# A change to a kernel

A Trainium2 kernel in raw Bass. Each change is traced through the code before it is run; then its result is given, and at the end why.

## The inputs

The reference program's inputs, by name, type and shape:

~~~text
L0_attn_x: float32 [1, 2048, 128]
L0_attn_ln1_w: float32 [128]
L0_attn_mu_r: float32 [128]
L0_attn_mu_k: float32 [128]
L0_attn_mu_v: float32 [128]
L0_attn_mu_w: float32 [128]
L0_attn_mu_g: float32 [128]
L0_attn_Wr: float32 [128, 128]
L0_attn_Wk: float32 [128, 128]
L0_attn_Wv: float32 [128, 128]
L0_attn_Wg: float32 [128, 128]
L0_attn_Wo: float32 [128, 128]
L0_attn_w0: float32 [128]
L0_attn_wA: float32 [128, 64]
L0_attn_wB: float32 [64, 128]
L0_attn_u: float32 [16, 8]
L0_attn_gn_w: float32 [16, 8]
L0_attn_gn_b: float32 [16, 8]
L0_attn_ln2_w: float32 [128]
L0_attn_ffn_w1: float32 [128, 512]
L0_attn_ffn_w2: float32 [512, 128]
L0_ffn_w_switch: float32 [128, 8]
L0_ffn_b_switch: float32 [8]
L0_ffn_w1: float32 [8, 128, 512]
L0_ffn_b1: float32 [8, 512]
L0_ffn_w2: float32 [8, 512, 128]
L0_ffn_b2: float32 [8, 128]
L0_c: float32 [1, 128]
L0_wmod: float32 [128, 768]
L1_attn_in_proj_w: float32 [512, 128]
L1_attn_conv_w: float32 [256, 1, 4]
L1_attn_conv_b: float32 [256]
L1_attn_x_proj_w: float32 [296, 256]
L1_attn_dt_proj_w: float32 [256, 8]
L1_attn_dt_proj_b: float32 [256]
L1_attn_A_log: float32 [256, 16]
L1_attn_D_param: float32 [256]
L1_attn_out_proj_w: float32 [128, 256]
L1_ffn_gate_w: float32 [16, 128]
L1_ffn_expert_bias: float32 [16]
L1_ffn_w_gate: float32 [16, 128, 128]
L1_ffn_w_up: float32 [16, 128, 128]
L1_ffn_w_down: float32 [16, 128, 128]
L1_ffn_shared_gate_w: float32 [128, 128]
L1_ffn_shared_up_w: float32 [128, 128]
L1_ffn_shared_down_w: float32 [128, 128]
L1_c: float32 [1, 128]
L1_wmod: float32 [128, 768]
~~~

## The kernel

This version passes the check below. Parts that the changes do not touch are left out, as marked.

~~~python
import itertools
from contextlib import ExitStack
import concourse.bass as bass
from concourse import mybir
P = 128
T = 2048
N = 512
NCH = T // N
WD_AT = 38600
ARENA_W = WD_AT + 3 * 17 * P
NT = T // P
H, DK = 16, 8
# ... lines 13 to 19 left out
NS = 16
DI = 2
KC = 4
DTR = 8
E1, TOPK = 16, 8
NQ = NCH * NS
TURNS = NCH * (E1 + 1)
LAG = 4
LAST = NCH - 1
SIDE_STEPS = {"y_copy": ["y_copy_0", "y_copy_1"], "gated": ["gated_0", "gated_1"], "rsF": ["lnF", "rsF"], "turned": ["g_turned"]}
def chain(engine, names, first=NS):
    return [((i + 1) * first + at, name, i) for i in range(LAST) for at, name in names if (engine, name, i) not in (("pe", "g_router", 1), ("act", "g_act", 1))]
def by_turn(*parts):
    table = {}
    for q, name, i in sorted(itertools.chain(*parts), key=lambda item: item[0]):
        table.setdefault(q, []).append((name, i))
    return table
SIDE_AT = {
    "pe": by_turn(chain("pe", [(5, "m_half"), (6, "m_out"), (7, "centre_x"), (8, "centreF"), (9, "varF"), (13, "g_router")]),
                  [(18, "Du0", 1), (19, "Du1", 1), (34, "Du0", 2), (50, "Du0", LAST), (51, "Du1", LAST)],
                  [(62, "g_router", 1), (45, "g_turn", 0), (NQ + 9, "g_turn", 1), (NQ + 15, "g_turn", 2), (NQ + 28, "g_turn", LAST)],
                  [(NQ + 8, "m_half", LAST), (NQ + 8, "m_out", LAST), (NQ + 11, "centreF", LAST), (NQ + 13, "varF", LAST), (NQ + 17, "g_router", LAST)]),
    "act": by_turn(chain("act", [(2, "y_copy"), (6, "gam"), (7, "sqF"), (9, "rsF"), (11, "modF"), (12, "g_act"), (12, "x_hi")]),
                   [(63, "g_act", 1), (46, "turned", 0), (NQ + 10, "turned", 1), (NQ + 16, "turned", 2), (NQ + 29, "turned", LAST)],
                   [(NQ + 11, "sqF", LAST), (NQ + 14, "rsF", LAST), (NQ + 16, "modF", LAST), (NQ + 18, "g_act", LAST), (NQ + 19, "x_hi", LAST)]),
    "dve": by_turn(chain("dve", [(10, "normF")]), [(NQ + 5, "gated", LAST), (NQ + 9, "x_mamba", LAST), (NQ + 15, "normF", LAST)],
                   [(start + k // pace, f"gating{k}", i) for i, (start, pace) in enumerate(((28, 1), (NQ + 1, 4), (NQ + 6, 1), (NQ + 20, 1))) for k in range(4)]),
    "pool": by_turn(chain("pool", [(1, "gated"), (7, "x_mamba"), (12, "x_lo")]), [(NQ + 20, "x_lo", LAST)]),
}
def side_names(name, i):
    if name.startswith("gating"):
        return G_LAST if name[-1] == "0" and i == LAST else G_STEPS[int(name[-1])]
    if name == "g_act" and i < LAST:
# ... lines 53 to 69 left out
STEP_POOL = {4: ("dtg_0", 1), 6: ("dtg_1", 1), 8: ("du_0", 1), 10: ("du_1", 1), 12: ("z0_full", 2), 14: ("z1_full", 2), 15: ("z0_full", 3), 16: ("z1_full", 3),
             17: ("dtg_0", 2), 20: ("dtg_1", 2), 21: ("du_0", 2), 24: ("du_1", 2), 25: ("z0_full", 1), 28: ("z1_full", 1),
             29: ("dtg_0", 3), 32: ("dtg_1", 3), 36: ("du_0", 3), 40: ("du_1", 3)}
# ... lines 73 to 75 left out
VEC = ["ln1_w", "mu_r", "mu_k", "mu_v", "mu_w", "mu_g", "w0", "u", "gn_w", "gn_b", "ln2_w",
       "c0", "c1", "b_rows", "eps5", "eps6", "two", "one", "x_low", "x_sign", "w_low", "w_sign",
       "dt_b0", "dt_b1", "D0", "D1", "cb0", "cb1"] + [f"cw{c}_{j}" for c in range(DI) for j in range(KC)] + \
    [f"A{c}_{n}" for c in range(DI) for n in range(NS)]
CORE = {"centre": P, "mean": P, "eye": P}
CST = {"head_sum": P, "gn_mean": P, "gn_centre": P, "reduce": 2 * 32, "spread": DK * P}
CSTB = {"iota": E0 * CAP, "tri": P, "ones": P, "rank": NT * E0, "seg": NT * E0, "iota_p": E0, "b_switch": NT * E0,
        "w_switch": E0, "b1": E0 * NF, "b2": E0 * P}
WC = {"diag": DI * P, "in": 2 * DI * P, "xp": DI * (DI * P + 3 * 2 * NS + 3 * DTR), "dtp": DI * P, "out": DI * P, "gate": E1, "g_bias": NT // NCH * E1}
BC3 = 3 * 2 * NS
XPW = DI * P + 3 * 2 * NS + 3 * DTR
DT3 = slice(BC3, BC3 + 3 * DTR)
# ... lines 88 to 113 left out
def one(*steps):
    return [(s, 0) for s in steps]
def sequences():
# ... lines 117 to 123 left out
    add(pe, ln_pe, one("mod0", "mod1"), rm_pe, *(each_chunk(s) for s in ["k", "v", "lora_a", "r"]), one("lora_b"))
    add(act, one("c_exp"), ln_act, rm_act[:3], rm_act[NCH:NCH + 2], rm_act[3:4], rm_act[NCH + 2:], one("spread_r"),
        *(each_chunk(s) for s in ["k_copy", "v_copy", "lora_tanh"]),
        one("v_hi"), [("v_hi", 1), ("r_copy", 0), ("v_hi", 2), ("r_copy", 1), ("v_hi", 3), ("r_copy", 2), ("r_copy", 3)], each_chunk("w_exp", "decay"))
    add(dve, one("c_one", "c_recip", "c_silu", "normA"), [("normA", 1)], one("mod_copy", "mod_ca", "modA"), [("modA", 1), ("normA", 2), ("modA", 2), ("normA", 3), ("modA", 3)],
        one("mod_copy1", "mod_ca1", "mod_sign", "mod_sign2", "mod_abs", "mod_floor", "mod_gate"),
        *([("normB", i)] + ([("xx", i - 1)] if i else []) for i in range(NCH)), [("xx", NCH - 1)],
        *(each_chunk(s) for s in ["mix_k", "mix_v", "mix_w", "mix_r", "mix_g", "ruk"]), one("s_zero"))
    add(pool, one("h1_zero"))
    add(pool, each_chunk("v_lo"))
    dve.append(("kv0", 0))
    kv_name = lambda q: (f"kv{ORDER[q % DK]}", q // DK)
    for q in range(KV_AHEAD):
        if kv_aside(q):
            pool.append(kv_name(q))
    for q in range(NR + LAG_R - 1):
        i, k = divmod(q, DK)
        if q < NR:
            pe.append((f"spread{ORDER[k]}", i))
            if q < LAST:
                pe.append(("lora_b", q + 1))
            if 0 <= q - GATE_COLUMN < NCH:
                pe += [("g", q - GATE_COLUMN), ("head_ruk", q - GATE_COLUMN)]
            if k == 0:
                act.append(("decay_bank", i))
            if kv_aside(q):
                act.append((f"spread_copy{ORDER[k]}", i))
            if 0 <= q - GATE_COLUMN < NCH:
                act.append(("g_silu", q - GATE_COLUMN))
            if 0 <= q - GN_COLUMN < NCH:
                act += [("gn_b_gate", q - GN_COLUMN), ("gn_w_gate", q - GN_COLUMN)]
            if q + 1 < NR and not kv_aside(q + 1):
                dve.append(kv_name(q + 1))
            dve.append((f"scan{ORDER[k]}", i))
            if 0 <= q - BONUS_COLUMN < NCH:
                dve.append(("bonus", q - BONUS_COLUMN))
            pool.append((f"prod{ORDER[k]}", i))
            if kv_aside(q + KV_AHEAD):
                pool.append(kv_name(q + KV_AHEAD))
            if i and k == DK - 1:
                dve.append(("o", i - 1))
# ... lines 165 to 171 left out
    add(pe, [("gn_var", 2), ("gn_centred", 3), ("wo_b", 0), ("gn_var", 3), ("wo", 0)], wo(1), one("msC"), wo(2), [("wo_b", 3), ("msC", 1), ("wo", 3), ("msC", 2), ("msC", 3)])
    add(act, *(gn_rs(i) for i in range(NCH)), one("sqC"), rs_c(0), [("sqC", 1)], rs_c(1), [("sqC", 2), ("sqC", 3)], rs_c(2), rs_c(3))
    add(dve, gn_norm(0), [("gn_scaled", 1), ("o", LAST), ("gn_err", 1), ("gn_norm", 1)], gn_norm(2), one("x1"), gn_norm(3), [("x1", 1)], norm_c(0), [("x1", 2), ("x1", 3)],
        *(norm_c(i) for i in range(1, NCH)))
    add(pool, one("gn_gate", "f_w_hi"), [("gn_gate", 1), ("gn_gate", 2)], one("f_w_lo"), [("gn_gate", 3)])
    add(pool, each_chunk("f_x_lo"))
    ln_pe, ln_act, ln_dve = layernorm("D")
    for i in range(NCH + 1):
        if i < NCH:
            pe += [(f"up{f}", i) for f in range(NF)] + ([("centreD", i - 2)] if i >= 2 else [])
            act += [(s, i) for s in ("gelu0", "gelu1", "f_hi0", "gelu2", "f_hi1", "gelu3", "f_hi2", "f_hi3")]
            if i >= 2:
                act.append(("sqD", i - 2))
            pool += [("f_lo0", i), ("f_lo2", i)]
            dve.append(("f_lo1", i))
        if i == NCH:
            pe.append(("varD", 0))
        if i:
            pe += [(f"down{f}", i - 1) for f in range(NF)]
            dve += [("ffn_sum", i - 1)] + ([("f_lo3", i)] if i == LAST else []) + [("x_attn", i - 1)]
# ... lines 192 to 194 left out
    add(pe, one("router"), [("h_turn", t) for t in range(NT // 2)], one("prefix", "totals"), [("h_turn", t) for t in range(NT // 2, NT)], one("slot_turn"),
        [("dispatch", t) for t in range(SCALE_AT)], one("scale_turn"), [("dispatch", t) for t in range(SCALE_AT, NT)], [("e_up", 0), ("e_up", 1)])
    ln_rs = lambda i: [("lnD", i), ("rsD", i)]
    add(act, ln_rs(0), ln_rs(1), [("sqD", 2), ("sqD", 3)], ln_rs(2), ln_rs(3), [("h_turned", 0), ("h_turned", 1)], one("r_exp"),
        [("h_turned", 2), ("h_turned", 3)], one("slot_row", "scale_row", "buf0"), [("e_relu", 1)])
    add(dve, ln_dve, one(*R_STEPS[:8]), [("h_turned_lo", 0)], one(*R_STEPS[8:]))
    for t in range(NT):
        if t % 4 == 2 and t < NT - 4:
            dve.append(("h_turned_lo", t // 4 + 1))
        dve.append(("onehot", t))
        if t in SCALE_STEPS:
            dve.append((SCALE_STEPS[t], 0))
    add(dve, one("buf1"), [("e_relu", 0)])
# ... lines 208 to 213 left out
    places = lambda i: [(f"place{e}", i) for e in range(E0)]
    xb, z = (lambda i: [("xb0", i), ("xb1", i)]), (lambda i: [("z0", i), ("z1", i)])
    sums = lambda i: [("moe_sum", i), ("moe_scaled", i)]
    conv = lambda c, i: [(f"conv{c}_{j}", i) for j in range(KC - 1)]
    ln_rs, xb_copy = (lambda i: [("lnE", i), ("rsE", i)]), (lambda i: [("xb0_copy", i), ("xb0_scaled", i), ("xb1_copy", i), ("xb1_scaled", i)])
    u, z_silu, dt = (lambda i: [("u0", i), ("u1", i)]), (lambda i: [("z0_silu", i), ("z1_silu", i)]), (lambda i: [("dt0", i), ("dt1", i)])
    raw, sp = (lambda i: [("bc_hi", i), ("dt_hi", i)]), (lambda i: [("sp_0", i), ("sp_1", i)])
    add(pe, [(f"combine{j}", 0) for j in range(E0 - 2, E0)], combine(1), [("centreE", 0)], combine(2), [("varE", 0), ("centreE", 1)], combine(3), [("varE", 1)], xb(0),
        [("centreE", 2), ("varE", 2)], xb(1), [("centreE", 3), ("varE", 3)], xb(2), xb(3),
        [("bc", 0), ("gate0", 0), ("bc", 1), ("gate1", 0), ("z0", 0), ("bc", 2), ("z1", 0)], dt(0), [("bc", 3)], dt(1), dt(2), dt(3))
    add(act, one("a_exp"), [("sqE", 0)], ln_rs(0), [("sqE", 1), ("modE", 0)], ln_rs(1), xb_copy(0), [("sqE", 2), ("modE", 1)], ln_rs(2), xb_copy(1), [("sqE", 3), ("modE", 2)], ln_rs(3),
        [("modE", 3)], u(0), one("dt_w_hi"), xb_copy(2), raw(0), u(1), xb_copy(3), [("gate0_tanh", 0)], raw(1), u(2), [("gate1_tanh", 0), ("z0_silu", 0)], raw(2),
        [("z1_silu", 0)], u(3), one("bc_mid"), sp(0), sp(1), sp(2), sp(3))
# ... lines 227 to 234 stand in the diff
            engines[engine].extend((step, j) for step in side_names(name, j))
    def y_names(q):
        j, y = divmod(q - LAG, NS)
        return ([("Du1", 2)] if (j, y) == (2, 0) else []) + [(f"y{y}_{c}", j) for c in range(DI)]
    for q in range(NQ + TURNS + LAG_E):
        i, n = divmod(q, NS)
        m = q - NQ
        mi, e = divmod(m, E1 + 1)
        if q < NQ:
            decs = [(f"dec{n}_0", i), (f"dec{n}_1", i)]
# ... lines 245 to 251 stand in the diff
                pe += [("Du0", 0), ("Du1", 0)]
        else:
            side_add("pe", q)
            if 0 < m < TURNS:
                pe += ([(f"hg{e}", mi)] if m > 1 else []) + [(f"hu{e}", mi)]
        if m == 0:
            pe += [("hg0", 0)] + y_names(q) + [("hg1", 0)] + y_names(q + 1) + [("hu0", 0)]
        elif LAG <= q < NQ + LAG - 1:
            pe += y_names(q + (m > 0))
        if m >= LAG_E:
            pe.append((f"hd{(m - LAG_E) % (E1 + 1)}", (m - LAG_E) // (E1 + 1)))
        if LAG <= q and q in GATE_PE:
            pe += GATE_PE[q]
# ... lines 265 to 270 left out
        if q in SPLIT_AT:
            act.append(("w_hi", SPLIT_AT[q]))
            pool.append(("w_lo", SPLIT_AT[q]))
        if 0 <= m < TURNS:
            act.append((f"silu{e}", mi))
        if 1 <= m <= TURNS:
            act.append((f"h_hi{(m - 1) % (E1 + 1)}", (m - 1) // (E1 + 1)))
        if q + 1 < NQ:
            dve.append((f"dbu{(q + 1) % NS}", (q + 1) // NS))
        if q < NQ:
            dve += [(f"st{n}_0", i), (f"st{n}_1", i)]
            pool += [(f"sc{n}_0", i), (f"sc{n}_1", i)]
            if q in STEP_POOL:
                pool.append(STEP_POOL[q])
            if q in LO_AT:
                pool.append(("bc_lo", LO_AT[q]))
            if n % CARRY_TURNS == CARRY_TURNS - 1:
                pool.append((f"carry{n // CARRY_TURNS}", i))
        side_add("dve", q)
        side_add("pool", q)
        if 0 <= m < TURNS:
            dve += [(f"hh{e}", mi)] + ([(f"hw{e}", mi)] if e < E1 else [])
            pool.append((f"h_lo{e}", mi))
            if mi and e == LAG_E + 1:
                dve.append(("x_out", mi - 1))
    dve.append(("x_out", NCH - 1))
# ... lines 297 to 305 left out
def build(nc, X_in, vec_in, core_in, cst_in, wA_in, wmod_in, cstB_in, wB1_in, wB2_in, wC_in, sel_in, wD_in, out):
# ... lines 307 to 321 left out
    with ctx:
# ... lines 323 to 341 left out
        def upto(step, i=0):
            engine, n = count[step, i]
            return finished[engine], n
        def done(step, i=0):
            engine, n = count[step, i]
            assert order[engine].pop(0) == (step, i), (step, i)
            return finished[engine], 1
        def turn(step, q):
            return upto(step.format(q % NS), q // NS)
# ... lines 351 to 358 left out
        core = sb("core", [P, core_n])
# ... lines 360 to 362 left out
        sel = sb("sel", [96, NS, P], bf16)
        BC = sb("bc", [96, T], bf16)
        CARRY = sb("carry", [P, DI * NS])
        ABASE = sb("abase", [P, DI * NS])
# ... lines 367 to 372 left out
        ps = ctx.enter_context(nc.psum_tensor("ps", [P, 8 * N], f32))
        def col(name):
            k = VEC.index(name)
            return vec[:, k:k + 1]
# ... lines 377 to 395 left out
        S = area(0, DK * SV).rearrange("p (v t) -> p v t", v=DK)
# ... lines 397 to 452 left out
        ring = lambda buf, s: buf.rearrange("p (s t) -> p s t", s=s)
        CBR = ring(area(at, C_RING * N), C_RING)
        DBU = ring(area(at + C_RING * N, DBU_RING * N), DBU_RING)
        assert at + (C_RING + DBU_RING) * N <= WD_AT
        WM = 3 * (E1 + 1)
        whi_at = ST_RING * N
        prc_at = whi_at + WM * P
        raw_at = prc_at + PR_RING * N
        assert raw_at + 2 * WD_STEP * P <= wide_at
        PRC = ring(area(prc_at, PR_RING * N), PR_RING)
        WRAW = ring(area(raw_at, 2 * WD_STEP * P), 2)
        R1 = area(place_at[0], T)
        DT_HI, DT_X, DT_WHI, DT_W = (over_arena(name, at_k, n, f32r)[DT3] for name, at_k, n in
                                     (("dt_hi", place_at[0], T), ("dt_x", wide_at + 4 * DI * T + C_RING * N, T), ("dt_w_hi", 2780, DI * P), ("dt_w", WD_AT + 3 * T, DI * P)))
        SPR0 = area(te_at, DI * N).rearrange("p (c t) -> p c t", c=DI)
        def step_size(c, i):
            return SPR0[:, c, :] if i == 0 else ch(DU[:, c, :], i)
        HD, TF = Z[:, 0, :], Z[:, 1, :]
        x_parts = over_arena("x_parts", wide_at, 2 * T, f32r).rearrange("p (s t) -> p s t", s=2)
        w_parts = [w.rearrange("p (k m) -> p k m", k=WM) for w in (over_arena("w_hi", whi_at, WM * P, f32r), wd_flat)]
        at = 16400 + 2 * DI * T
        HWP = over_arena("h_parts", at, 8 * N, f32r).rearrange("p (s r t) -> p s r t", s=2, r=4)
        at += DI * T
        HH, HW, SG = (ring(area(at + k * H_RING * N, n * N), n) for k, n in enumerate((H_RING, H_RING, 2)))
        assert at + (2 * H_RING + 2) * N <= wide_at + 4 * DI * T
        wd_part = lambda k: slice(k * WD_STEP, min((k + 1) * WD_STEP, WM))
        part_of = lambda k: k // WD_STEP
        raw_part = lambda k: WRAW[:, k % 2, 0:(wd_part(k).stop - wd_part(k).start) * P].rearrange("p (k m) -> p k m", m=P)
        DIAG = lambda c: WC_("diag")[:, c * P:(c + 1) * P]
        GAM = lambda i: ch(DTG[:, 0, :], i)
        WEIGHT = lambda i: TF[:, i * N + 128:i * N + 192]
        LEFT = lambda i: TF[:, i * N + 192:i * N + 256]
        INVERSE = lambda i: TF[:, i * N + 256:i * N + 260]
# ... lines 486 to 495 left out
        def ch(buf, i, off=0):
            return buf[:, i * N + off:(i + 1) * N + off]
        def half(h, i, rows=P):
            return ps[0:rows, (4 * h + i) * N:(4 * h + i + 1) * N]
        def bank(b, lo=0, hi=P):
            return ps[lo:hi, b * N:(b + 1) * N]
# ... lines 502 to 506 left out
        def expert_b1(e, f):
            a = cb_at["b1"][0] + e * NF + f
            return cstB[:, a:a + 1]
        @block.sync
        def _(sp):
# ... lines 512 to 520 left out
            sp.dma_start(sel[:], sel_in).then_inc(wc_loaded, 16)
# ... lines 522 to 532 left out
            def keep_c_rows(i):
                sp.wait_ge(*upto("bc_r1", i))
                sp.dma_start(c_rows[i * NS:(i + 1) * NS, :], ch(R1, i)[NS:2 * NS]).then_inc(c_rows_kept, 16)
            def c_row(q):
                i = q // NS
                if q % NS == 0:
                    sp.wait_ge(c_rows_kept, 16 * (i + 1))
                if q >= C_RING:
                    sp.wait_ge(*turn("sc{}_1", q - C_RING))
# ... lines 542 to 561 left out
            def weight_row(i, e):
# ... lines 563 to 569 left out
                elif r == 3:
                    sp.wait_ge(*upto(f"sc{NS - 1}_1", NCH - 1))
# ... lines 572 to 582 left out
        def _(pe):
# ... lines 584 to 625 left out
            def gn_var(i):
                pe.wait_ge(*upto("gn_sq", i))
                pe.wait_ge(*(column("scan{}", (2 * DK - 1) if i == 0 else NR - 1) if i % 2 == 0 else upto("o", LAST - 1 + i // 2)))
# ... lines 629 to 643 left out
            for q in range(NR + LAG_R - 1):
                i, v = q // DK, ORDER[q % DK]
                if q < NR:
# ... lines 647 to 652 left out
                    if q < LAST:
# ... lines 654 to 696 left out
            for i in range(NCH + 1):
# ... lines 698 to 705 left out
                if i == 1:
                    pe.wait_ge(*upto("f_x_hi", LAST))
# ... lines 708 to 808 left out
            def x_proj(out, i, col0, rows, cs=range(DI)):
                for c in cs:
                    b = c * XPW + col0
                    last = mm(out, WC_("xp")[:, b:b + rows], ch(U[:, c, :], i), start=(c == 0), stop=(c == DI - 1))
                return last
            def bc(i):
                pe.wait_ge(*upto("u1", i))
                x_proj(half(1, i, DT3.stop), i, DI * P, DT3.stop).then_inc(*done("bc", i))
            def z(c):
                a = wc_at["in"][0] + (DI + c) * P
                pe.wait_ge(*upto(f"gate{c}_tanh", 0))
                mm(half(c, 0), wC[:, a:a + P], ch(HC, 0), start=True, stop=True).then_inc(*done(f"z{c}", 0))
            def dt(i):
                pe.wait_ge(*upto("dt_parts", i))
                for c in range(DI):
                    if i == 0:
                        pe.wait_ge(*upto(f"z{c}_silu", 0))
                    mm(half(c, i), DT_W[:, c * P:(c + 1) * P], ch(DT_X, i), start=True, stop=True).then_inc(*done(f"dt{c}", i))
            bc(0)
            x_proj(half(0, 0), 0, 0, P).then_inc(*done("gate0", 0))
            bc(1)
            pe.wait_ge(*upto("dt_parts", 0))
            x_proj(half(1, 0), 0, P, P).then_inc(*done("gate1", 0))
            z(0)
            bc(2)
            z(1)
            dt(0)
            bc(3)
            dt(1)
            dt(2)
            dt(3)
            halves = [item for items in GATE_PE.values() for item in items if item[0][-1] == "a"]
            def gates(q):
                for step, i in GATE_PE.get(q, ()):
                    if step[0] == "z":
                        c = int(step[1])
                        pe.wait_ge(*upto(f"gate{c}_tanh", NCH - 1))
                        if i != 2:
                            pe.wait_ge(*upto(f"z{c}_half", {3: 2, 1: 3}[i]))
                        a = wc_at["in"][0] + DI * P
                        mm(bank(2 + c), wC[:, a + c * P:a + (c + 1) * P], ch(HC, i), start=True, stop=True).then_inc(*done(step, i))
                        continue
                    c = int(step[4])
                    split = (f"gate{c}a", i) in halves
                    cs = range(DI) if not split else range(1) if step[-1] == "a" else range(1, DI)
                    if 0 in cs:
                        pe.wait_ge(*(upto(f"gate{c}_tanh", i - 1) if i > 1 else upto("sp_0", 2 + c)))
                    x_proj(bank(2 + c), i, c * P, P, cs).then_inc(*done(step, i))
            def d_u(c, i):
                if i == 0:
                    pe.wait_ge(*upto("sp_0", c))
                elif i == 1:
                    pe.wait_ge(*upto(f"z{c}_half", 1))
                elif i == 2:
                    pe.wait_ge(*(upto("g_w", 0) if c else upto("lnF", 0)))
                else:
                    pe.wait_ge(*(upto("normF", 1) if c else upto("g_turned", 0)))
                mm(bank(c + 2 * (i % 2)), DIAG(c), ch(U[:, c, :], i), start=True, stop=False).then_inc(*done(f"Du{c}", i))
            def y_sum(q):
                i, n = divmod(q, NS)
                if n == 0 and i == 2:
                    d_u(1, 2)
                for c in range(DI):
                    pe.wait_ge(*upto(f"sc{n}_{c}", i))
                    mm(bank(c + 2 * (i % 2)), CORE_("eye"), PRC[:, (2 * q + c) % PR_RING, :], start=False, stop=(n == NS - 1)).then_inc(*done(f"y{n}_{c}", i))
            def m_half(i):
                out_product(0, i, "m_half")
            def m_out(i):
# ... lines 877 to 884 left out
            def centre_f(i):
                b = bank(2 * (i % 2) + 1)
                if i < LAST:
# ... lines 888 to 903 left out
            def g_turn(i):
# ... lines 905 to 907 left out
                elif i == 1:
                    pe.wait_ge(*upto("gated_1", LAST))
# ... lines 910 to 926 left out
            def down(m):
                i, e = divmod(m, E1 + 1)
                if e == 0:
                    pe.wait_ge(*(upto("x_out", i - 2) if i >= 2 else upto("lnF", LAST) if i else upto("g_w", 1)))
                pe.wait_ge(*upto(f"h_hi{e}", i))
                product(bank(hd_bank(i)), 3 * e + 2, [HWP[:, p, m % 4, :] for p in range(2)], (f"h_lo{e}", i),
                        start=(e == 0), stop=(e == E1)).then_inc(*done(f"hd{e}", i))
            def gate_product(m):
                i, e = divmod(m, E1 + 1)
                pe.wait_ge(*upto("x_lo", i))
                if i == 0:
                    pe.wait_ge(*upto("w_lo", part_of(3 * e + 2)))
                if m < 2:
                    pe.wait_ge(*turn("dbu{}", NQ - 2 + m))
                else:
                    pe.wait_ge(*expert("silu{}", m - 2))
                product(bank(4 + m % 2), 3 * e, [ch(x_parts[:, p, :], i) for p in range(2)], None).then_inc(*done(f"hg{e}", i))
            def up_product(m):
# ... lines 945 to 958 stand in the diff
                if q == 0:
                    d_u(0, 0)
                    d_u(1, 0)
                side_work(q)
            side_work(NQ)
            gate_product(0)
            y_sum(NQ - LAG)
            gate_product(1)
            y_sum(NQ - LAG + 1)
            up_product(0)
            for m in range(1, TURNS + LAG_E):
                side_work(NQ + m)
                if 1 < m < TURNS:
                    gate_product(m)
# ... lines 973 to 979 left out
        def _(act):
# ... lines 981 to 988 left out
            def rsqrt_of(k, h, buf, eps, waits, i):
                for w in waits:
                    act.wait_ge(*upto(w, i))
                A(ch(buf, i), half(h, i), ACT.Ln, bias=eps).then_inc(*done(f"ln{k}", i))
# ... lines 993 to 1006 left out
            rsqrt("A", 1, T1, col("eps5"), ["varA"])
            for i in range(NCH - 1):
                square_of("sqB", ch(HLN, i), T2, ["modA"], i)
            rsqrt_of("B", 0, T2, col("eps6"), ["msB"], 0)
            square_of("sqB", ch(HLN, LAST), T2, ["modA"], LAST)
            for i in range(1, NCH):
                rsqrt_of("B", 0, T2, col("eps6"), ["msB"], i)
# ... lines 1014 to 1020 left out
            def gn_gates(i):
# ... lines 1022 to 1024 left out
                A(ch(V, i), ch(G, i), ACT.Copy, scale=col("gn_b")).then_inc(*done("gn_b_gate", i))
                act.wait_ge(*upto("gn_b_gate", i))
                A(ch(G, i), ch(G, i), ACT.Copy, scale=col("gn_w")).then_inc(*done("gn_w_gate", i))
# ... lines 1028 to 1041 left out
            for i in range(NCH):
                act.wait_ge(*upto("lora_b", i))
                A(ch(DEC, i), half(0, i), ACT.Exp, bias=col("w0")).then_inc(*done("w_exp", i))
# ... lines 1045 to 1069 left out
            def gn_rsqrt(i):
                square_of("gn_sq", half(1, i), T1, ["gn_centred"], i)
                act.wait_ge(*upto("gn_var", i))
                A(ch(T1, i), bank(VAR_BANK[i]), ACT.Ln, bias=col("eps5")).then_inc(*done("gn_ln", i))
# ... lines 1074 to 1079 left out
            def rsqrt_c(i):
                b = bank(VAR_BANK[i])
                act.wait_ge(*upto("msC", i))
                A(b, b, ACT.Ln, bias=col("eps6")).then_inc(*done("lnC", i))
# ... lines 1084 to 1115 left out
            rsqrt_of("D", 1, TB, col("eps5"), ["varD"], 0)
            rsqrt_of("D", 1, TB, col("eps5"), ["varD"], 1)
            square_of("sqD", half(0, 2), TB, ["centreD"], 2)
            square_of("sqD", half(0, 3), TB, ["centreD"], 3)
            for i in range(2, NCH):
                rsqrt_of("D", 1, TB, col("eps5"), ["varD"], i)
# ... lines 1122 to 1136 left out
            def e_relu(e):
# ... lines 1138 to 1140 left out
                for f in range(NF):
                    last = A(HS[:, e % 2, f, :], bank(6 + e % 2)[:, f * P:(f + 1) * P], ACT.Relu, bias=expert_b1(e, f))
# ... lines 1143 to 1149 left out
            def stats_e(i):
                square_of("sqE", half(1, i), TE, ["centreE"], i)
                rsqrt_of("E", 0, TE, col("eps5"), ["varE"], i)
            def xb_copy(i):
                for c in range(DI):
                    act.wait_ge(*upto(f"xb{c}", i))
                    A(XBP[:, c, i * N + 3:(i + 1) * N + 3], half(1 - c, i), ACT.Copy).then_inc(*done(f"xb{c}_copy", i))
                    A(half(1 - c, i), half(1 - c, i), ACT.Identity, scale=col(f"cw{c}_{KC - 1}"), bias=col(f"cb{c}")).then_inc(*done(f"xb{c}_scaled", i))
            def mod_e(i):
                act.wait_ge(*upto("normE", i))
                A(ch(HC, i), ch(HC, i), ACT.Identity, scale=modcol(1, CA), bias=modcol(1, SA)).then_inc(*done("modE", i))
            a0 = VEC.index("A0_0")
            A(ABASE[:], vec[:, a0:a0 + DI * NS], ACT.Exp).then_inc(*done("a_exp"))
            square_of("sqE", half(1, 0), TE, ["centreE"], 0)
            for i in range(NCH):
                rsqrt_of("E", 0, TE, col("eps5"), ["varE"], i)
# ... lines 1166 to 1173 left out
            def proj_out(i):
                act.wait_ge(*upto("bc", i))
                A(ch(BC, i), half(1, i, BC3), ACT.Copy, scale=col("b_rows")[0:BC3]).then_inc(*done("bc_hi", i))
                A(ch(DT_HI, i), half(1, i)[DT3], ACT.Copy, scale=col("x_sign")[DT3]).then_inc(*done("dt_hi", i))
            def u(i):
                for c in range(DI):
                    act.wait_ge(*upto(f"conv{c}_{KC - 2}", i))
                    A(ch(U[:, c, :], i), half(1 - c, i), ACT.Silu).then_inc(*done(f"u{c}", i))
            def z_silu(c):
                act.wait_ge(*upto(f"z{c}", 0))
                A(ch(Z[:, c, :], 0), half(c, 0), ACT.Silu).then_inc(*done(f"z{c}_silu", 0))
            def bc_mid(i):
                act.wait_ge(*upto("bc_r1", i))
                A(ch(BC, i)[0:64], ch(R1, i)[0:64], ACT.Copy).then_inc(*done("bc_mid", i))
            def gate_tanh(c, i):
                act.wait_ge(*upto(f"gate{c}", i))
                A(ch(DTG[:, c, :], i), half(c, 0) if i == 0 else bank(2 + c), ACT.Tanh, scale=0.5).then_inc(*done(f"gate{c}_tanh", i))
                if i:
                    act.wait_ge(*upto(f"gate{c}_tanh", i))
                    A(ch(DTG[:, c, :], i), ch(DTG[:, c, :], i), ACT.Identity, bias=col("two")).then_inc(*done(f"gate{c}_two", i))
            def softplus(i):
                for c in range(DI):
                    act.wait_ge(*upto(f"dt{c}", i))
                    A(step_size(c, i), half(c, i), ACT.Softplus, bias=col(f"dt_b{c}")).then_inc(*done(f"sp_{c}", i))
            def z_parts(c, i):
                act.wait_ge(*upto(f"z{c}", i))
                A(ZT[c, i], bank(2 + c), ACT.Tanh, scale=0.5).then_inc(*done(f"z{c}_tanh", i))
                A(ch(Z[:, c, :], i), bank(2 + c), ACT.Copy, scale=0.5).then_inc(*done(f"z{c}_half", i))
                act.wait_ge(*upto(f"z{c}_tanh", i))
                A(ZT[c, i], ZT[c, i], ACT.Identity, bias=col("one")).then_inc(*done(f"z{c}_one", i))
            u(0)
            act.wait_ge(wc_loaded, 32)
            A(DT_WHI, WC_("dtp")[DT3], ACT.Copy, scale=col("w_sign")[DT3]).then_inc(*done("dt_w_hi"))
            xb_copy(2)
            proj_out(0)
            u(1)
            xb_copy(3)
            gate_tanh(0, 0)
            proj_out(1)
            u(2)
            gate_tanh(1, 0)
# ... lines 1215 to 1226 left out
            def rs_f(i):
# ... lines 1228 to 1230 left out
                A(ch(TF, i), bank(2 * (i % 2)), ACT.Ln, bias=col("eps5")).then_inc(*done("lnF", i))
# ... lines 1232 to 1235 left out
            def y_copy(i):
                for c in range(DI):
                    act.wait_ge(*upto(f"y{NS - 1}_{c}", i))
# ... lines 1239 to 1242 left out
            def mod_f(i):
                act.wait_ge(*upto("normF", i))
                A(ch(HD, i), ch(HD, i), ACT.Identity, scale=modcol(1, CB), bias=modcol(1, SB_)).then_inc(*done("modF", i))
            def g_act(i):
                act.wait_ge(*upto("g_router", i))
                if i < LAST:
                    A(scores(i, 0), scores(i, 1), ACT.Exp, scale=-1.0).then_inc(*done("g_act", i))
                    act.wait_ge(*upto("g_act", i))
                    A(scores(i, 1), scores(i, 0), ACT.Identity, bias=col("one")).then_inc(*done("g_one", i))
                else:
                    A(scores(i, 0), scores(i, 1), ACT.Tanh, scale=0.5).then_inc(*done("g_act", i))
            def x_hi(i):
                act.wait_ge(*upto("modF", i))
                A(ch(x_parts[:, 0, :], i), ch(HD, i), ACT.Copy).then_inc(*done("x_hi", i))
            act.wait_ge(*upto("a_neg"))
            def decays(q):
                i, n = divmod(q, NS)
                if q == 0:
                    act.wait_ge(*upto("sp_1", LAST))
                for c in range(DI):
                    if q:
                        act.wait_ge(*turn(f"st{{}}_{c}", q - 1))
                    if n == 0:
                        act.wait_ge(*upto(f"dtg_{c}", i))
                    A(bank(6 + c), ch(DTG[:, c, :], i), ACT.Exp,
                      scale=ABASE[:, c * NS + n:c * NS + n + 1]).then_inc(*done(f"dec{n}_{c}", i))
                if q in MID_AT:
                    bc_mid(MID_AT[q])
            def split(k):
                act.wait_ge(wd_loaded[k], 16)
                if k == 0:
                    act.wait_ge(*upto("bc_lo", LAST))
                A(w_parts[0][:, wd_part(k), :], raw_part(k), ACT.Copy).then_inc(*done("w_hi", k))
            def turned(i):
                act.wait_ge(*upto("g_turn", i))
                if i:
                    act.wait_ge(*upto(f"y{NS - 1}_1", NCH - 1))
# ... lines 1280 to 1293 left out
            def h_hi(q):
                i, e = divmod(q, E1 + 1)
# ... lines 1296 to 1299 left out
            for q in range(TURNS):
                i, e = divmod(q, E1 + 1)
# ... lines 1302 to 1310 left out
        def _(dve):
            tt, ts, stt = nc.vector.tensor_tensor, nc.vector.tensor_scalar, nc.vector.scalar_tensor_tensor
            red = nc.vector.tensor_reduce
            dve.wait_ge(*upto("c_exp"))
            ts(mtmp[:, 2:4], mtmp[:, 0:2], 1.0, None, ALU.add).then_inc(*done("c_one"))
# ... lines 1316 to 1319 left out
            def norm_of(k, h, dst, buf, layer, scale, shift, i):
# ... lines 1321 to 1323 left out
                ts(ch(dst, i), ch(dst, i), modcol(layer, scale), modcol(layer, shift), ALU.mult, ALU.add).then_inc(*done(f"mod{k}", i))
# ... lines 1325 to 1330 left out
            def mod_a(i):
                dve.wait_ge(*upto("normA", i))
                ts(ch(HLN, i), ch(HLN, i), modcol(0, CA), modcol(0, SA), ALU.mult, ALU.add).then_inc(*done("modA", i))
            m3 = mod[:].rearrange("p (k s) -> p k s", s=3)
            g3, a3, s3 = (mtmp[:, 8 + 4 * k:12 + 4 * k] for k in range(3))
            def mod_of(layer, copied, plus_one):
# ... lines 1337 to 1339 left out
                ts(m3[:, 2 * layer:2 * layer + 2, 1], m3[:, 2 * layer:2 * layer + 2, 1], 1.0, None, ALU.add).then_inc(*done(plus_one))
# ... lines 1341 to 1350 left out
            ts(g3, m3[:, :, 2], 0.0, None, ALU.is_ge).then_inc(*done("mod_sign"))
            dve.wait_ge(*upto("mod_sign"))
            ts(s3, g3, 2.0, -1.0, ALU.mult, ALU.add).then_inc(*done("mod_sign2"))
            stt(a3, m3[:, :, 2], -1.0, m3[:, :, 2], ALU.mult, ALU.max).then_inc(*done("mod_abs"))
            dve.wait_ge(*upto("mod_abs"))
            ts(a3, a3, GATE_FLOOR, None, ALU.max).then_inc(*done("mod_floor"))
# ... lines 1357 to 1360 left out
            def norm_b(i):
                dve.wait_ge(*upto("rsB", i))
                stt(ch(H1, i, 1), ch(HLN, i), col("ln1_w"), ch(T2, i), ALU.mult, ALU.mult).then_inc(*done("normB", i))
# ... lines 1364 to 1370 left out
            xx(LAST)
            def mix(step, mu, dst, waits):
                for i in range(NCH):
# ... lines 1374 to 1376 left out
                    stt(ch(dst, i), ch(XX, i), col(mu), ch(H1, i, 1), ALU.mult, ALU.add).then_inc(*done(step, i))
# ... lines 1378 to 1382 left out
            for i in range(NCH):
                dve.wait_ge(*upto("r_copy", i))
                dve.wait_ge(*upto("lora_a", i))
                stt(ch(M2, i), ch(R, i), col("u"), ch(K, i), ALU.mult, ALU.mult).then_inc(*done("ruk", i))
# ... lines 1387 to 1389 left out
            dve.wait_ge(*upto("mix_g", LAST))
# ... lines 1391 to 1427 left out
            def norm_c(i):
                b = bank(VAR_BANK[i])
                dve.wait_ge(*upto("rsC", i))
                stt(ch(M0, i), ch(HLN, i), col("ln2_w"), b, ALU.mult, ALU.mult).then_inc(*done("normC", i))
                stt(ch(f_x_parts[:, 0, :], i), ch(HLN, i), col("ln2_w"), b, ALU.mult, ALU.mult).then_inc(*done("f_x_hi", i))
# ... lines 1433 to 1435 left out
            o(LAST)
# ... lines 1437 to 1453 left out
            for i in range(NCH + 1):
                if i < NCH:
                    f_lo(1, i)
                if i:
# ... lines 1458 to 1460 left out
                    if i == LAST:
# ... lines 1462 to 1486 left out
            step("r_base", ts, BASE, BEST, -float(CAP), float(E0 * CAP), ALU.mult, ALU.add)
# ... lines 1488 to 1511 left out
            for t in range(NT):
# ... lines 1513 to 1516 left out
                ts(OH1[:, t % 2, :], CB_("iota"), SLOT[:, t:t + 1], None, ALU.is_equal).then_inc(*done("onehot", t))
# ... lines 1518 to 1521 left out
            def e_relu(e):
# ... lines 1523 to 1525 left out
                for f in range(NF):
                    last = ts(HS[:, e % 2, f, :], bank(6 + e % 2)[:, f * P:(f + 1) * P], expert_b1(e, f), 0.0, ALU.add, ALU.max)
                last.then_inc(*done("e_relu", e))
            def place(e, i):
# ... lines 1530 to 1532 left out
                ts(place_of(i)[:, e, :], ch(SLB, i), CB_("iota_p")[:, e:e + 1], None, ALU.is_equal).then_inc(*done(f"place{e}", i))
# ... lines 1534 to 1559 left out
            def bc_r1(i):
                dve.wait_ge(*upto("bc_hi", i))
                tt(ch(R1, i)[0:BC3], half(1, i, BC3), ch(BC, i), ALU.subtract).then_inc(*done("bc_r1", i))
            def dt_parts(i):
                dve.wait_ge(*upto("dt_hi", i))
                stt(ch(DT_X, i), half(1, i)[DT3], col("x_low")[DT3], ch(DT_HI, i), ALU.mult, ALU.subtract).then_inc(*done("dt_parts", i))
            def rest(i):
                bc_r1(i)
                dt_parts(i)
            def conv(c, i):
                dve.wait_ge(*upto(f"xb{c}_scaled", i))
                for j in range(KC - 1):
                    if j:
                        dve.wait_ge(*upto(f"conv{c}_{j - 1}", i))
                    stt(half(1 - c, i), XBP[:, c, i * N + j:(i + 1) * N + j], col(f"cw{c}_{j}"), half(1 - c, i),
                        ALU.mult, ALU.add).then_inc(*done(f"conv{c}_{j}", i))
# ... lines 1576 to 1589 left out
            conv(0, 0)
            norm_e(2)
            conv(1, 0)
            norm_e(3)
            conv(0, 1)
            conv(1, 1)
            dve.wait_ge(*upto("dt_w_hi"))
            stt(DT_W, WC_("dtp")[DT3], col("w_low")[DT3], DT_WHI, ALU.mult, ALU.subtract).then_inc(*done("dt_w"))
            conv(0, 2)
            rest(0)
            conv(1, 2)
            conv(0, 3)
            rest(1)
            conv(1, 3)
            dve.wait_ge(*upto("a_exp"))
            ts(ABASE[:], ABASE[:], -0.5, None, ALU.mult).then_inc(*done("a_neg"))
# ... lines 1606 to 1613 stand in the diff
                dve.wait_ge(*upto(f"sp_{c}", 0))
                stt(ch(DTG[:, c, :], 0), ch(DTG[:, c, :], 0), 2.0, step_size(c, 0), ALU.add, ALU.mult).then_inc(*done(f"dtg_{c}", 0))
            def dbu(q):
                i, n = divmod(q, NS)
                dve.wait_ge(*upto(f"b{n}", i))
                if n == 0:
                    dve.wait_ge(*upto("du_1", i))
                if q >= DBU_RING // DI:
                    dve.wait_ge(*turn("st{}_1", q - DBU_RING // DI))
                a = (DI * q) % DBU_RING
                tt(DBU[:, a:a + DI, :], bank(4 + q % 2).unsqueeze(1).to_broadcast([P, DI, N]), DU[:, :, i * N:(i + 1) * N],
                   ALU.mult).then_inc(*done(f"dbu{n}", i))
            def x_mamba(i):
                dve.wait_ge(*upto("m_out", i))
                stt(ch(X, i), bank(2 * (i % 2)), modcol(1, GA), ch(X, i), ALU.mult, ALU.add).then_inc(*done("x_mamba", i))
            def norm_f(i):
                dve.wait_ge(*upto("rsF", i))
                tt(ch(HD, i), bank(2 * (i % 2) + 1), ch(TF, i), ALU.mult).then_inc(*done("normF", i))
            def gated(i):
                for c in range(DI):
# ... lines 1634 to 1639 stand in the diff
                    k = 2 * n + c
                    dve.wait_ge(*upto(f"dec{n}_{c}", i))
                    dve.wait_ge(*upto(f"dbu{n}", i))
                    if q >= ST_RING // DI:
                        dve.wait_ge(*carried(q - ST_RING // DI))
                    nc.vector.tensor_tensor_scan(ST[:, k % ST_RING, :], bank(6 + c), DBU[:, (2 * q + c) % DBU_RING, :], CARRY[:, k:k + 1],
                                                 ALU.mult, ALU.add).then_inc(*done(f"st{n}_{c}", i))
            def carried(q):
                i, n = divmod(q, NS)
                return upto(f"carry{n // CARRY_TURNS}", i)
            scores3 = lambda i, k: scores(i, k).rearrange("p (t e) -> p t e", e=E1)
            best8 = lambda i: TF[:, i * N + 264:i * N + 296].rearrange("p (t k) -> p t k", k=8)
            def gate_score(i):
                if i < LAST:
                    dve.wait_ge(*upto("g_one", i))
                    nc.vector.reciprocal(scores(i, 0), scores(i, 1)).then_inc(*done("g_score", i))
                else:
                    dve.wait_ge(*upto("g_act", i))
                    ts(scores(i, 0), scores(i, 0), 0.5, 0.5, ALU.mult, ALU.add).then_inc(*done("g_half", i))
            def gate_top(i):
                dve.wait_ge(*upto("g_score" if i < LAST else "g_half", i))
# ... lines 1661 to 1683 left out
            for q in range(NQ):
                if q + 1 < NQ:
                    dbu(q + 1)
# ... lines 1687 to 1692 left out
            for q in range(TURNS):
                i, e = divmod(q, E1 + 1)
# ... lines 1695 to 1711 left out
        def _(pool):
# ... lines 1713 to 1760 left out
            def bc_lo(i):
                pool.wait_ge(*upto("bc_mid", i))
                nc.gpsimd.tensor_tensor(ch(BC, i)[0:32], ch(R1, i)[0:32], ch(BC, i)[0:32], ALU.subtract).then_inc(*done("bc_lo", i))
            def dtg(c, i):
                pool.wait_ge(*upto(f"gate{c}_two", i))
                mul(ch(DTG[:, c, :], i), ch(DTG[:, c, :], i), step_size(c, i)).then_inc(*done(f"dtg_{c}", i))
            def du(c, i):
                pool.wait_ge(*upto(f"sp_{c}", i))
                if i:
                    pool.wait_ge(*upto(f"dtg_{c}", i))
                mul(ch(DU[:, c, :], i), ch(U[:, c, :], i), step_size(c, i)).then_inc(*done(f"du_{c}", i))
# ... lines 1772 to 1784 left out
            def times_c(q):
                i, n = divmod(q, NS)
                for c in range(DI):
                    pool.wait_ge(*upto(f"st{n}_{c}", i))
                    pool.wait_ge(c_loaded[q % C_RING], 16 * (q // C_RING + 1))
                    if q >= LAG:
                        pool.wait_ge(*turn(f"y{{}}_{c}", q - LAG))
# ... lines 1792 to 1799 left out
            def carry(q):
                i, n = divmod(q, NS)
# ... lines 1802 to 1822 left out
            for q in range(TURNS):
                i, e = divmod(q, E1 + 1)
# ... lines 1825 to 1831 left out
def kernel(**inputs):
# ... lines 1833 to 1840 left out
    vecs = dict(L0, u=L0["u"].reshape(-1), gn_w=by_value(L0["gn_w"].reshape(-1), 0), gn_b=by_value(L0["gn_b"].reshape(-1), 0),
                c0=a["L0_c"][0], c1=a["L1_c"][0], eps5=np.full(P, 1e-5, np.float32), eps6=np.full(P, 1e-6, np.float32), two=np.full(P, 2, np.float32), one=np.full(P, 1, np.float32))
# ... lines 1843 to 1854 left out
    dt_c, bc_c, gate_c = xp[:, :, :DTR], xp[:, :, DTR:DTR + 2 * NS], xp[:, :, DTR + 2 * NS:]
# ... lines 1856 to 1866 left out
    for c in range(DI):
        part = slice(c * P, (c + 1) * P)
        vecs.update({f"dt_b{c}": M["dt_proj_b"][part], f"D{c}": M["D_param"][part], f"cb{c}": M["conv_b"][part]})
        vecs.update({f"cw{c}_{j}": M["conv_w"][part, 0, j] for j in range(KC)})
        vecs.update({f"A{c}_{n}": M["A_log"][part, n] for n in range(NS)})
    vecs["b_rows"] = (np.arange(P) // NS % 2 == 0).astype(np.float32)
    for name, part in ("x", 1), ("w", 2):
        low = (np.arange(P) - BC3) // DTR == part
# ... lines 1875 to 1890 left out
    core = np.concatenate([c[n].astype(np.float32) for n in CORE], 1)
# ... lines 1892 to 1894 left out
    c = {"iota": row(1 + np.arange(E0 * CAP)), "tri": np.triu(np.ones((P, P))) - 1, "ones": np.ones((P, P)),
         "rank": row(np.tile(E0 - experts, NT)), "seg": row(np.tile(np.arange(NT) > 0, E0)),
         "iota_p": slots, "b_switch": row(np.tile(F0["b_switch"], NT)), "w_switch": F0["w_switch"],
         "b1": F0["b1"].reshape(E0, NF, P).transpose(2, 0, 1).reshape(P, -1), "b2": row(F0["b2"].reshape(-1))}
    cstB = np.concatenate([c[n].astype(np.float32) for n in CSTB], 1)
    bf = mybir.dt.np(mybir.dt.bfloat16)
    sel = np.zeros((3, 2 * NS, NS, P), np.float32)
    sel[:, np.arange(NS), np.arange(NS)] = 1
    sel = sel.reshape(96, NS, P).astype(bf)
    nc = bacc.Bacc("TRN2", target_bir_lowering=False, num_devices=1)
    arrays = {"x": x, "vec": vec, "core": core, "cst": cst, "wA": wA, "wmod": wmod, "cstB": cstB, "wB1": w1B, "wB2": w2B, "wC": wC,
              "sel": sel, "wD": wD}
    aps = []
    for name, v in arrays.items():
        arrays[name] = v = np.ascontiguousarray(v)
        aps.append(nc.dram_tensor(f"in_{name}", v.shape, mybir.dt.from_np(v.dtype), kind="ExternalInput").ap())
# ... lines 1911 to 1914 left out
~~~

## The check

Each version is built for the chip and then run in the instruction-level simulator with its race detector on. The run must end, and the outputs must be finite and agree with the reference within bounds. A version can fail by a data race, a semaphore race, a deadlock, NaN or inf, wrong values, a read of memory that it has not written, or a refusal by the build. The simulator fills memory that was never written with NaN and refuses most reads of bytes that still belong to an earlier tile. The race detector takes semaphore waits and drains, with what follows from them, as order. Queue order serves between TensorE's matmuls and transposes, except in the row-tile case below; on another engine it does not order a compute instruction's write after an earlier compute instruction's read, whatever the distance. It also counts as data races, when nothing orders them, two engines on one PSUM bank and 32-partition quadrant, reads included; two matmuls from different row tiles of one tiling mode into one bank and quadrant; and two Pool instructions in which different Q7 cores both read or both write the same 16 partitions, the cores being counted from each operand's start partition. A wait on an engine's compute instruction covers its earlier compute instructions. Most reads of SBUF or PSUM bytes last written under another tensor's name are refused, padding included.

## Change 1, to the kernel above

~~~diff
--- before.py
+++ after.py
@@ -227,8 +227,8 @@
     norm_e = lambda i: [("normE", i)]
     rest = lambda i: [("bc_r1", i), ("dt_parts", i)]
     add(dve, [("kept_x", 0), ("kept_x", 1)], sums(0), places(3), one("xb_zero"), [("kept_x", 2)], sums(1), norm_e(0), [("kept_x", 3)], sums(2), norm_e(1), sums(3), conv(0, 0), norm_e(2), conv(1, 0), norm_e(3),
-        conv(0, 1), conv(1, 1), one("dt_w"), conv(0, 2), rest(0), conv(1, 2), conv(0, 3), rest(1), conv(1, 3), one("a_neg", "st_zero"), rest(2), [("bc_hi", LAST), ("bc_r1", LAST), ("dt_hi", LAST), ("dt_parts", LAST)],
-        [("dtg_0", 0), ("dtg_1", 0), ("dbu0", 0)])
+        conv(0, 1), conv(1, 1), one("dt_w"), conv(0, 2), rest(0), conv(1, 2), conv(0, 3), rest(1), conv(1, 3), one("a_neg", "st_zero"), rest(2), [("dt_hi", LAST), ("dt_parts", LAST)],
+        [("dtg_0", 0), ("dtg_1", 0), ("dbu0", 0), ("bc_hi", LAST), ("bc_r1", LAST)])
     add(pool, each_chunk("x_moe"), [("bc_lo", 0), ("du_0", 0), ("du_1", 0)])
     def side_add(engine, q):
         for name, j in SIDE_AT[engine].get(q, ()):
@@ -245,7 +245,7 @@
             act += decs
             if q in MID_AT:
                 act.append(("bc_mid", MID_AT[q]))
-            pe.append((f"b{n}", i))
+            pe += [("b0", 0), ("b1", 0)] if q == 0 else [(f"b{n}", i)] if q > 1 else []
             if q < LAG:
                 pe += GATE_PE.get(q, [])
             if q == 0:
@@ -945,14 +945,20 @@
                 i, e = divmod(m, E1 + 1)
                 pe.wait_ge(*(weighted(m - 2) if m >= 2 else upto(f"st{NS - 1}_{m}", NCH - 1)))
                 product(bank(6 + m % 2), 3 * e + 1, [ch(x_parts[:, p, :], i) for p in range(2)], None).then_inc(*done(f"hu{e}", i))
+            def spread_b(q):
+                i, n = divmod(q, NS)
+                if q >= 2:
+                    pe.wait_ge(*turn("dbu{}", q - 2))
+                mm(bank(4 + q % 2), sel[:, n, :], BC[:, i * N:(i + 1) * N], start=True, stop=True).then_inc(*done(f"b{n}", i))
             pe.wait_ge(*upto("sp_1", 1))
             for q in range(NQ):
                 i, n = divmod(q, NS)
                 if n == 0:
                     pe.wait_ge(*upto("bc_lo", i))
-                if q >= 2:
-                    pe.wait_ge(*turn("dbu{}", q - 2))
-                mm(bank(4 + q % 2), sel[:, n, :], BC[:, i * N:(i + 1) * N], start=True, stop=True).then_inc(*done(f"b{n}", i))
+                if q != 1:
+                    spread_b(q)
+                if q == 0:
+                    spread_b(1)
                 if q >= LAG:
                     y_sum(q - LAG)
                 gates(q)
@@ -1606,8 +1612,6 @@
             nc.vector.memset(CARRY[:], 0.0).then_inc(*done("st_zero"))
             rest(2)
             dve.wait_ge(*upto("bc", LAST))
-            ts(ch(BC, LAST), half(1, LAST, BC3), col("b_rows")[0:BC3], None, ALU.mult).then_inc(*done("bc_hi", LAST))
-            bc_r1(LAST)
             ts(ch(DT_HI, LAST), half(1, LAST)[DT3], col("x_sign")[DT3], None, ALU.mult).then_inc(*done("dt_hi", LAST))
             dt_parts(LAST)
             for c in range(DI):
@@ -1634,6 +1638,8 @@
                     dve.wait_ge(*upto(f"y{NS - 1}_{c}", i))
                     tt(ch(U[:, c, :], i), bank(c + 2 * (i % 2)), ch(Z[:, c, :], i), ALU.mult).then_inc(*done(f"gated_{c}", i))
             dbu(0)
+            ts(ch(BC, LAST), half(1, LAST, BC3), col("b_rows")[0:BC3], None, ALU.mult).then_inc(*done("bc_hi", LAST))
+            bc_r1(LAST)
             def states(q):
                 i, n = divmod(q, NS)
                 for c in range(DI):
~~~

### Trace

1. Hunks in order.
   - The `dve` order list moves `("bc_hi", LAST), ("bc_r1", LAST)` behind `("dbu0", 0)`.
   - The `pe` order list emits `b0` and `b1` of chunk 0 at q = 0, nothing at q = 1, and `b{n}` from q = 2.
   - The TensorE body wraps the same product in `spread_b`, issued for 0 and 1 at q = 0. It touches banks 4 and 5, `sel` and `BC`.
   - The VectorE body drops the `ts` into `ch(BC, LAST)` and `bc_r1(LAST)` from before `dt_hi`.
   - The same two are added after `dbu(0)`. They touch `half(1, LAST, BC3)`, `BC` and `R1`.

2. Do lists and bodies agree?
   - TensorE at q = 0 issues b0, b1, then `gates(0)`, then Du0 and Du1. The list has b0, b1, GATE_PE, Du.
   - At q = 1 the guard `if q != 1` skips the product, and the list adds nothing. At q = 2 the body issues b2 once, after `turn("dbu{}", 0)`; at q = 63 it issues b15 of chunk 3, after dbu 61.
   - VectorE issues dt_hi, dt_parts, dtg_0, dtg_1, dbu0, bc_hi, bc_r1, as listed. The assert in `done` is satisfied at these places.

3. Is b1 safe at its earlier place? It writes bank(5), which was half(1, 1). The last printed reader there is `sp_1` of chunk 1, and `pe.wait_ge(*upto("sp_1", 1))` precedes the loop. ScalarE's earlier reads of bank 4 are covered as well. Its `BC` columns 0 to 511 are finished at `upto("bc_lo", 0)`, awaited at q = 0. Bank 5 is next read by dbu(1), which waits for b1. This move closes.

4. Does the later bc_hi create a cycle?
   - dbu(0) waits for b0 and for du_1 of chunk 0. b0 needs sp_1 of chunk 1 and bc_lo of chunk 0, which needs bc_mid and bc_r1 of chunk 0.
   - du_1 needs sp_1 of chunk 0. None of these needs bc_r1 of LAST. dt(3) needs only dt_parts of LAST, still issued before dbu(0). No cycle appears in the printed lines; the values in MID_AT are left out.

5. Which bank does the moved read use? `half(h, i)` is bank 4h + i, so half(1, 3) is bank 7. `bc(3)` writes partitions 0 to 119 there. The moved `ts` reads partitions 0 to 95, and `bc_r1(LAST)` reads them again. Who writes bank 7 next?
   - `dt(3)`, c = 1: `mm(half(c, i), DT_W[:, c * P:(c + 1) * P], ...)` is half(1, 3), bank 7, on all 128 partitions with start=True.
   - Its printed wait is `upto("dt_parts", i)` with i = 3. Formerly bc_hi and bc_r1 came earlier on VectorE, so this count covered them. Now they come after it and nothing holds dt1 back for them.

6. Is dt1 of chunk 3 ordered before the moved read? `dt(3)` stands before b0 in TensorE order, and dbu(0) waits for b0, a count that covers earlier TensorE instructions. The read therefore always follows the overwrite. bc_hi of chunk 3 takes step-size projections in place of B and C, so chunk 3 has wrong B rows and C rows.

7. Are ScalarE's uses of bank 7 ordered against that read?
   - `softplus(3)`, c = 1: `A(step_size(c, i), half(c, i), ACT.Softplus, ...)` reads bank 7 after only `upto("dt1", 3)`. VectorE reaches bc_hi of LAST knowing sp_1 only to chunk 1, through b0. Two engines may read one bank and quadrant with no order; the Trainium skill's PSUM page counts reads against reads as a collision.
   - `decays(0)`, c = 1: `A(bank(6 + c), ...)` writes bank 7. It waits for `sp_1` of LAST and `dtg_1` of chunk 0. The dtg_1 instruction is before dbu(0) and before the moved reads, so its count does not cover them. ScalarE's write of dec0_1 is unordered with both moved reads.
   - Could any printed wait close this? st0_1 waits for dec0_1 only after the moved reads, which is the wrong direction. For ScalarE, q = 1 waits for st0_1, too late for q = 0. It stays open.

8. Remaining places. The moved `ts` writes `BC` columns 1536 to 2047 while TensorE reads columns 0 to 511, so they are disjoint. `keep_c_rows(3)` and `bc_mid(3)` wait for bc_r1 of LAST and follow the move through the counts. The operand forms match the removed lines: one PSUM input for the `ts` and one for the subtraction.

9. Weighing. Two faults share one cause: wait dt_parts of LAST no longer covers the bank 7 reads. Stale-content damage gives finite wrong values in chunk 3, seen only at the final comparison. The missing order between VectorE's reads and ScalarE's softplus read and dec0_1 write of bank 7 exists on every schedule, and the race detector meets it during the run. The forecast is a data race on PSUM bank 7, with wrong values behind it.

Verdict before the run: it fails with a data race (chance of passing: 3 in 100).

### Result

The version failed with a data race.

~~~text
PsumBankConflict: PSUM bank conflict (core 0): DVE READ(ps) and the earlier Activation READ(ps) both use PSUM bank 7, partitions 0-31, and nothing orders them: the earlier instruction is Activation instruction #247 and engine DVE is only synchronized with Activation instructions through #243.
Prior Instruction I-3433 : ACT Activation wait:S[pe_done]>=283 out=[dt.float32@arena_set+32272:[[38600, 128], [1, 512]]] in=[dt.float32@ps_set+3584:[[4096, 128], [1, 512]], dt.float32@vec_set+23:[[68, 128], [1, 1]], 1, 0] func=ActivationFunctionType.Softplus  update:S[act_done]++1
Current Instruction I-4952 : DVE TensorScalarPtr out=[dt.bfloat16@bc_set+1536:[[2048, 96], [1, 512]]] in=[dt.float32@ps_set+3584:[[4096, 96], [1, 512]], dt.float32@vec_set+13:[[68, 96], [1, 1]]] op0=AluOpType.mult reverse0=False op1=AluOpType.bypass reverse1=False apply_transpose=False is_tensor_scalar_addr=False is_scalar_tensor_tensor=False is_tensor_tensor_scan=False negate_second_output=False  update:S[dve_done]++1
Prior Instruction Traceback:
  File
~~~

## Trying a fix

Step 7 found this. Activation #247 (I-3433) is sp_1 of chunk 3, reading bank 7; I-4952 is VectorE's moved bc_hi of LAST, synchronized only through #243, which is sp_1 of chunk 1. The reads must precede dt1 of LAST, hence dbu(0), which waits for b0 behind it.

~~~diff
--- before.py
+++ after.py
@@ -229,5 +229,5 @@
     add(dve, [("kept_x", 0), ("kept_x", 1)], sums(0), places(3), one("xb_zero"), [("kept_x", 2)], sums(1), norm_e(0), [("kept_x", 3)], sums(2), norm_e(1), sums(3), conv(0, 0), norm_e(2), conv(1, 0), norm_e(3),
         conv(0, 1), conv(1, 1), one("dt_w"), conv(0, 2), rest(0), conv(1, 2), conv(0, 3), rest(1), conv(1, 3), one("a_neg", "st_zero"), rest(2), [("dt_hi", LAST), ("dt_parts", LAST)],
-        [("dtg_0", 0), ("dtg_1", 0), ("dbu0", 0), ("bc_hi", LAST), ("bc_r1", LAST)])
+        [("dtg_0", 0), ("dtg_1", 0), ("bc_hi", LAST), ("bc_r1", LAST), ("dbu0", 0)])
     add(pool, each_chunk("x_moe"), [("bc_lo", 0), ("du_0", 0), ("du_1", 0)])
     def side_add(engine, q):
@@ -824,4 +824,6 @@
                     if i == 0:
                         pe.wait_ge(*upto(f"z{c}_silu", 0))
+                    if i == LAST and c == 1:
+                        pe.wait_ge(*upto("bc_r1", i))
                     mm(half(c, i), DT_W[:, c * P:(c + 1) * P], ch(DT_X, i), start=True, stop=True).then_inc(*done(f"dt{c}", i))
             bc(0)
@@ -1618,4 +1620,6 @@
                 dve.wait_ge(*upto(f"sp_{c}", 0))
                 stt(ch(DTG[:, c, :], 0), ch(DTG[:, c, :], 0), 2.0, step_size(c, 0), ALU.add, ALU.mult).then_inc(*done(f"dtg_{c}", 0))
+            ts(ch(BC, LAST), half(1, LAST, BC3), col("b_rows")[0:BC3], None, ALU.mult).then_inc(*done("bc_hi", LAST))
+            bc_r1(LAST)
             def dbu(q):
                 i, n = divmod(q, NS)
@@ -1639,6 +1643,4 @@
                     tt(ch(U[:, c, :], i), bank(c + 2 * (i % 2)), ch(Z[:, c, :], i), ALU.mult).then_inc(*done(f"gated_{c}", i))
             dbu(0)
-            ts(ch(BC, LAST), half(1, LAST, BC3), col("b_rows")[0:BC3], None, ALU.mult).then_inc(*done("bc_hi", LAST))
-            bc_r1(LAST)
             def states(q):
                 i, n = divmod(q, NS)
~~~

The new wait puts dt1 of LAST behind both bank 7 reads, and sp_1 and dec0_1 follow dt1. VectorE's preceding dtg steps need only sp_0 and sp_1 of chunk 0, so no cycle appears. The two reads stay behind dt_hi, dt_parts and dtg, and the b0 and b1 pair is kept. The list matches the body. The remaining risk is a left-out line that depended on the early b1 or the old order, which is small. Chance of passing: 92 in 100.

The patched version passed the check.

The patched version passed: `dt1` of `LAST` waits for `bc_r1`, and the softplus and `dec0_1` follow it. The patch cures the fault; the run does not test each hunk alone, and it was not run on a chip. Given up is `dbu(0)` ahead of the two reads, and `dt1`, with `b0` behind it, now also waits through the `dtg` steps.

## Why change 1 failed

The deciding rule is the checker's bank and quadrant rule, given by the message; the Trainium skill's PSUM page states it for silicon, read against read included. Before the change, the place of both reads ahead of `dt_parts` of `LAST` let `dt(3)`'s wait cover them. A chip would be harmed: the moved read always finds overwritten data, and overlapping accesses also collide (chip not run).

The trace in hindsight. Step 5 decided it, by finding that `upto("dt_parts", i)` lost its cover of the bank 7 reads; step 7 then named the exact pair in the message. The result settles the softplus pair. The overwrite of step 6 and the `dec0_1` write of step 7 follow from the printed code, but the failing run stopped before showing either. The patched version has neither: `dt1` of chunk 3 waits for `bc_r1` of `LAST`, and `dec0_1` follows through `sp_1` of `LAST`. Step 4 left the `MID_AT` values open, as they are not printed.

To carry over. When a PSUM read is moved later on its engine, look for waits on a neighbouring instruction that covered it only by queue position, and list each later writer and reader of that bank on other engines.
